# A change to a kernel

A Trainium2 kernel in Tile. Each change is traced through the code before it is run; then its result is given, and at the end why.

## The inputs

From the reference program:

~~~python
kernel_name = 'mk_conv_preact_d2_conv_nhwc192_392c75'
~~~

The reference program's inputs, by name, type and shape:

~~~text
x: float32 [8, 64, 64, 192]
L0_conv_in_proj_w: float32 [768, 192]
L0_conv_conv_w: float32 [384, 1, 3, 3]
L0_conv_conv_b: float32 [384]
L0_conv_x_proj_weight: float32 [2, 44, 384]
L0_conv_dt_projs_weight: float32 [2, 384, 12]
L0_conv_dt_projs_bias: float32 [2, 384]
L0_conv_A_logs: float32 [768, 16]
L0_conv_Ds: float32 [768]
L0_conv_ln_w: float32 [384]
L0_conv_ln_b: float32 [384]
L0_conv_out_proj_w: float32 [192, 384]
L1_conv_in_proj_w: float32 [768, 192]
L1_conv_conv_w: float32 [384, 1, 3, 3]
L1_conv_conv_b: float32 [384]
L1_conv_x_proj_weight: float32 [4, 128, 384]
L1_conv_dt_projs_weight: float32 [4, 384, 96]
L1_conv_dt_projs_bias: float32 [4, 384]
L1_conv_A_logs: float32 [1536, 16]
L1_conv_Ds: float32 [1536]
L1_conv_ln_gamma: float32 [384]
L1_conv_ln_beta: float32 [384]
L1_conv_out_proj_w: float32 [192, 384]
~~~

## The kernel

This version passes the check below.

~~~python
from contextlib import ExitStack
import concourse.bass as bass
import concourse.tile as tile
from concourse import mybir
from concourse.bass import ds
from concourse.masks import make_identity
from concourse._compat import with_exitstack
F32 = mybir.dt.float32
AF = mybir.ActivationFunctionType
ALU = mybir.AluOpType
PSUM = bass.MemoryType.PSUM
DRAM = bass.MemoryType.DRAM
P = 128
B = 8
H = 64
W = 64
L = H * W
C = 192
CP = 96
CT = 2
D = 384
DT = 3
NS = 16
T = 512
NCH = L // T
RB = T // W
GN_EPS = 1e-5
LN_EPS = 1e-5
L0_DIRS = [(False, False), (False, True)]
L1_DIRS = [(False, False), (True, False), (False, True), (True, True)]
def vss_layer(tc, name, x_src, x_dst, w, dirs, rank, gate, consts):
    nc = tc.nc
    ident, grp, mean_w, eps_gn, eps_ln = consts
    K = len(dirs)
    R = rank + 2 * NS
    with ExitStack() as ctx:
        wp = ctx.enter_context(tc.tile_pool(name=f"{name}_w", bufs=1))
        w_in = wp.tile([CP, CT, 2 * D], F32, name="w_in")
        nc.sync.dma_start(out=w_in, in_=w["in_proj"].rearrange("(t p) e -> p t e", p=CP))
        w_x = wp.tile([P, DT, K, R], F32, name="w_x")
        for k in range(K):
            nc.scalar.dma_start(
                out=w_x[:, :, k, :], in_=w["x_proj"][k].rearrange("(t p) r -> p t r", p=P)
            )
        w_dt = wp.tile([rank, K, D], F32, name="w_dt")
        nc.sync.dma_start(out=w_dt, in_=w["dt_w"].rearrange("k r d -> r k d"))
        w_out = wp.tile([P, DT, C], F32, name="w_out")
        nc.scalar.dma_start(out=w_out, in_=w["out_proj"].rearrange("(t p) c -> p t c", p=P))
        cw = wp.tile([P, DT, 9], F32, name="cw")
        nc.sync.dma_start(out=cw, in_=w["conv_w"])
        cb = wp.tile([P, DT], F32, name="cb")
        nc.sync.dma_start(out=cb, in_=w["conv_b"])
        dtb = wp.tile([P, K, DT], F32, name="dtb")
        nc.sync.dma_start(out=dtb, in_=w["dt_b"])
        lnw = wp.tile([P, DT], F32, name="lnw")
        nc.sync.dma_start(out=lnw, in_=w["ln_w"])
        lnb = wp.tile([P, DT], F32, name="lnb")
        nc.sync.dma_start(out=lnb, in_=w["ln_b"])
        dsk = wp.tile([P, K, DT], F32, name="dsk")
        nc.sync.dma_start(out=dsk, in_=w["Ds"])
        a_neg = wp.tile([P, K, DT, NS], F32, name="a_neg")
        nc.sync.dma_start(out=a_neg, in_=w["A_logs"])
        a_flat = a_neg.rearrange("p k t n -> p (k t n)")
        nc.scalar.activation(a_flat, a_flat, AF.Exp)
        nc.vector.tensor_scalar_mul(a_flat, a_flat, -1.0)
        dsum = wp.tile([P, DT], F32, name="dsum")
        nc.vector.tensor_add(dsum, dsk[:, 0, :], dsk[:, 1, :])
        for k in range(2, K):
            nc.vector.tensor_add(dsum, dsum, dsk[:, k, :])
        big = ctx.enter_context(tc.tile_pool(name=f"{name}_big", bufs=1))
        with tc.For_i(0, B, 1) as b:
            xb = x_src[ds(b, 1)].rearrange("o (t p) l -> p (o t) l", p=CP)
            ob = x_dst[ds(b, 1)].rearrange("o (t p) l -> p (o t) l", p=CP)
            xc = big.tile([P, DT, L], F32, name="xc")
            yacc = big.tile([P, DT, L], F32, name="yacc")
            gm = big.tile([CP, CT], F32, name="gm")
            grs = big.tile([CP, CT], F32, name="grs")
            st = big.tile([P, NS, DT], F32, name="st")
            with tc.tile_pool(name=f"{name}_a1", bufs=1) as a1, tc.tile_pool(
                name=f"{name}_a2", bufs=2
            ) as a2, tc.tile_pool(name=f"{name}_psa", bufs=3, space=PSUM) as psa, tc.tile_pool(
                name=f"{name}_psg", bufs=1, space=PSUM
            ) as psg:
                xt = a1.tile([CP, CT, L], F32, name="xt")
                for q in range(4):
                    eng = nc.sync if q % 2 == 0 else nc.scalar
                    eng.dma_start(
                        out=xt[:, :, q * (L // 4) : (q + 1) * (L // 4)],
                        in_=xb[:, :, q * (L // 4) : (q + 1) * (L // 4)],
                    )
                bst = a1.tile([CP, CT, NCH, 6], F32, name="bst")
                mv = a1.tile([CP, CT, 2], F32, name="mv")
                for c in range(NCH):
                    for t in range(CT):
                        nc.vector.bn_stats(bst[:, t, c, :], xt[:, t, c * T : (c + 1) * T])
                for t in range(CT):
                    nc.vector.bn_aggr(mv[:, t, :], bst[:, t, :, :].rearrange("p c s -> p (c s)"))
                pg = psg.tile([CP, CT], F32, name="pg")
                nc.tensor.matmul(pg, grp, mv[:, :, 0], start=True, stop=True)
                nc.vector.tensor_copy(gm, pg)
                dv = a1.tile([CP, CT], F32, name="dv")
                nc.vector.tensor_sub(dv, mv[:, :, 0], gm)
                nc.vector.tensor_mul(dv, dv, dv)
                nc.vector.tensor_add(dv, dv, mv[:, :, 1])
                pg2 = psg.tile([CP, CT], F32, name="pg2")
                nc.tensor.matmul(pg2, grp, dv, start=True, stop=True)
                gsd = a1.tile([CP, CT], F32, name="gsd")
                nc.scalar.activation(gsd, pg2, AF.Sqrt, bias=eps_gn[:CP])
                nc.vector.reciprocal(grs, gsd)
                for c in range(NCH):
                    for t in range(CT):
                        nc.vector.tensor_scalar(
                            xt[:, t, c * T : (c + 1) * T],
                            xt[:, t, c * T : (c + 1) * T],
                            gm[:, t : t + 1],
                            grs[:, t : t + 1],
                            ALU.subtract,
                            ALU.mult,
                        )
                for dt in range(DT):
                    pad = a2.tile([P, H + 2, W + 2], F32, name="pad")
                    nc.gpsimd.memset(pad[:, 0, :], 0.0)
                    nc.gpsimd.memset(pad[:, H + 1, :], 0.0)
                    nc.gpsimd.memset(pad[:, 1 : H + 1, 0:1], 0.0)
                    nc.gpsimd.memset(pad[:, 1 : H + 1, W + 1 : W + 2], 0.0)
                    diag = a2.tile([P, 9, P], F32, name="diag")
                    for s in range(9):
                        nc.gpsimd.tensor_scalar_mul(diag[:, s, :], ident, cw[:, dt, s : s + 1])
                    for c in range(NCH):
                        pi = psa.tile([P, T], F32, name="pi")
                        for t in range(CT):
                            nc.tensor.matmul(
                                pi,
                                w_in[:, t, dt * P : (dt + 1) * P],
                                xt[:, t, c * T : (c + 1) * T],
                                start=(t == 0),
                                stop=(t == CT - 1),
                            )
                        nc.vector.tensor_copy(
                            pad[:, 1 + c * RB : 1 + (c + 1) * RB, 1 : W + 1],
                            pi.rearrange("p (h w) -> p h w", w=W),
                        )
                    for c in range(NCH):
                        pc = psa.tile([P, T], F32, name="pc")
                        for s in range(9):
                            dy, dx = divmod(s, 3)
                            nc.tensor.matmul(
                                pc,
                                diag[:, s, :],
                                pad[:, c * RB + dy : (c + 1) * RB + dy, dx : dx + W],
                                start=(s == 0),
                                stop=(s == 8),
                            )
                        xcs = xc[:, dt, c * T : (c + 1) * T]
                        nc.scalar.activation(xcs, pc, AF.Silu, bias=cb[:, dt : dt + 1])
                        nc.gpsimd.tensor_scalar_mul(
                            yacc[:, dt, c * T : (c + 1) * T], xcs, dsum[:, dt : dt + 1]
                        )
            def part(tl, c, cols):
                if cols:
                    return tl.rearrange("p t (h w) -> p t w h", w=W)[:, :, c * RB : (c + 1) * RB, :]
                return tl.rearrange("p t (h w) -> p t h w", w=W)[:, :, c * RB : (c + 1) * RB, :]
            def split(tl):
                return tl.rearrange("p t (a b) -> p t a b", a=RB)
            with tc.tile_pool(name=f"{name}_b2", bufs=2) as b2, tc.tile_pool(
                name=f"{name}_b3", bufs=3
            ) as b3, tc.tile_pool(name=f"{name}_ps2", bufs=2, space=PSUM) as ps2, tc.tile_pool(
                name=f"{name}_ps1", bufs=1, space=PSUM
            ) as ps1:
                for k, (cols, rev) in enumerate(dirs):
                    order = range(NCH - 1, -1, -1) if rev else range(NCH)
                    last = 0 if rev else T - 1
                    for ci, c in enumerate(order):
                        xck = part(xc, c, cols)
                        pd = ps2.tile([P, T], F32, name="pd", tag="proj", bufs=1)
                        for dt in range(DT):
                            nc.tensor.matmul(
                                pd[:R],
                                w_x[:, dt, k, :],
                                xck[:, dt],
                                start=(dt == 0),
                                stop=(dt == DT - 1),
                            )
                        xdbl = b2.tile([R, T], F32, name="xdbl")
                        nc.scalar.copy(xdbl, pd[:R])
                        pos = b2.tile([P, DT, T], F32, name="pos", bufs=1)
                        ex = b2.tile([P, DT, T], F32, name="ex", tag="hc")
                        for dt in range(DT):
                            pt = ps2.tile([P, T], F32, name="pt", tag="proj", bufs=1)
                            nc.tensor.matmul(
                                pt,
                                w_dt[:, k, dt * P : (dt + 1) * P],
                                xdbl[:rank],
                                start=True,
                                stop=True,
                            )
                            bias = dtb[:, k, dt : dt + 1]
                            nc.scalar.activation(ex[:, dt], pt, AF.Abs, bias=bias)
                            nc.vector.tensor_scalar(pos[:, dt], pt, bias, 0.0, ALU.add, ALU.max)
                        nc.scalar.activation(ex, ex, AF.Exp, scale=-1.0)
                        delta = b2.tile([P, DT, T], F32, name="delta")
                        du = b2.tile([P, DT, T], F32, name="du")
                        nc.gpsimd.tensor_scalar_add(du, ex, 1.0)
                        nc.scalar.activation(delta, du, AF.Ln)
                        nc.vector.scalar_tensor_tensor(
                            du, du, 1.0, ex, ALU.subtract, ALU.subtract
                        )
                        nc.vector.tensor_sub(delta, delta, du)
                        nc.gpsimd.tensor_add(delta, delta, pos)
                        nc.gpsimd.tensor_mul(split(du), split(delta), xck)
                        py = ps1.tile([P, DT, T], F32, name="py")
                        for n in range(NS):
                            pb = ps2.tile([P, T], F32, name="pb", bufs=1)
                            rb = rank + n
                            nc.tensor.matmul(
                                pb,
                                ident[:R, rb : rb + 1].to_broadcast([R, P]),
                                xdbl,
                                start=True,
                                stop=True,
                            )
                            pcb = ps2.tile([P, T], F32, name="pcb", tag="proj", bufs=1)
                            rc = rank + NS + n
                            nc.tensor.matmul(
                                pcb,
                                ident[:R, rc : rc + 1].to_broadcast([R, P]),
                                xdbl,
                                start=True,
                                stop=True,
                            )
                            cs = b2.tile([P, T], F32, name="cs")
                            nc.scalar.copy(cs, pcb)
                            da = b2.tile([P, DT, T], F32, name="da")
                            for dt in range(DT):
                                nc.scalar.activation(
                                    da[:, dt],
                                    delta[:, dt],
                                    AF.Exp,
                                    scale=a_neg[:, k, dt, n : n + 1],
                                )
                            hb = b3.tile([P, DT, T], F32, name="hb")
                            xb_ = ps1.tile([P, DT, T], F32, name="xb_")
                            nc.vector.tensor_mul(
                                xb_, du, pb.unsqueeze(1).to_broadcast([P, DT, T])
                            )
                            for dt in range(DT):
                                h, a, v = hb[:, dt], da[:, dt], xb_[:, dt]
                                if rev:
                                    h, a, v = h[:, ::-1], a[:, ::-1], v[:, ::-1]
                                init = 0.0 if ci == 0 else st[:, n, dt : dt + 1]
                                nc.vector.tensor_tensor_scan(h, a, v, init, ALU.mult, ALU.add)
                            if ci < NCH - 1:
                                nc.gpsimd.tensor_copy(st[:, n, :], hb[:, :, last])
                            hc = b2.tile([P, DT, T], F32, name="hc", tag="hc")
                            nc.gpsimd.tensor_mul(hc, hb, cs.unsqueeze(1).to_broadcast([P, DT, T]))
                            for dt in range(DT):
                                nc.tensor.matmul(
                                    py[:, dt],
                                    ident,
                                    hc[:, dt],
                                    start=(n == 0),
                                    stop=(n == NS - 1),
                                )
                        yk = part(yacc, c, cols)
                        nc.vector.tensor_add(yk, yk, split(py))
            with tc.tile_pool(name=f"{name}_c2", bufs=2) as c2, tc.tile_pool(
                name=f"{name}_psz", bufs=2, space=PSUM
            ) as psz, tc.tile_pool(name=f"{name}_pso", bufs=1, space=PSUM) as pso:
                for c in range(NCH):
                    sl = slice(c * T, (c + 1) * T)
                    xr = c2.tile([CP, CT, T], F32, name="xr")
                    nc.sync.dma_start(out=xr, in_=xb[:, :, sl])
                    xn = c2.tile([CP, CT, T], F32, name="xn")
                    for t in range(CT):
                        nc.vector.tensor_scalar(
                            xn[:, t],
                            xr[:, t],
                            gm[:, t : t + 1],
                            grs[:, t : t + 1],
                            ALU.subtract,
                            ALU.mult,
                        )
                    g = c2.tile([P, DT, T], F32, name="g")
                    for dt in range(DT):
                        pz = psz.tile([P, T], F32, name="pz")
                        for t in range(CT):
                            nc.tensor.matmul(
                                pz,
                                w_in[:, t, D + dt * P : D + (dt + 1) * P],
                                xn[:, t],
                                start=(t == 0),
                                stop=(t == CT - 1),
                            )
                        nc.scalar.activation(g[:, dt], pz, gate)
                    pm = psz.tile([P, T], F32, name="pm")
                    for dt in range(DT):
                        nc.tensor.matmul(
                            pm, mean_w, yacc[:, dt, sl], start=(dt == 0), stop=(dt == DT - 1)
                        )
                    yn = c2.tile([P, DT, T], F32, name="yn")
                    nc.vector.tensor_sub(
                        yn, yacc[:, :, sl], pm.unsqueeze(1).to_broadcast([P, DT, T])
                    )
                    sq = c2.tile([P, DT, T], F32, name="sq")
                    nc.gpsimd.tensor_mul(sq, yn, yn)
                    pv = pso.tile([P, T], F32, name="pv")
                    for dt in range(DT):
                        nc.tensor.matmul(
                            pv, mean_w, sq[:, dt], start=(dt == 0), stop=(dt == DT - 1)
                        )
                    rs = c2.tile([P, T], F32, name="rs")
                    nc.scalar.activation(rs, pv, AF.Sqrt, bias=eps_ln)
                    nc.vector.reciprocal(rs, rs)
                    nc.vector.tensor_mul(yn, yn, rs.unsqueeze(1).to_broadcast([P, DT, T]))
                    for dt in range(DT):
                        nc.vector.tensor_scalar(
                            yn[:, dt],
                            yn[:, dt],
                            lnw[:, dt : dt + 1],
                            lnb[:, dt : dt + 1],
                            ALU.mult,
                            ALU.add,
                        )
                    nc.gpsimd.tensor_mul(yn, yn, g)
                    po = pso.tile([CP, CT, T], F32, name="po")
                    for t in range(CT):
                        for dt in range(DT):
                            nc.tensor.matmul(
                                po[:, t],
                                w_out[:, dt, t * CP : (t + 1) * CP],
                                yn[:, dt],
                                start=(dt == 0),
                                stop=(dt == DT - 1),
                            )
                    ot = c2.tile([CP, CT, T], F32, name="ot")
                    nc.vector.tensor_add(ot, xr, po)
                    nc.sync.dma_start(out=ob[:, :, sl], in_=ot)
@with_exitstack
def two_vss_layers(ctx, tc, x, grp_d, w0, w1, out):
    nc = tc.nc
    cp = ctx.enter_context(tc.tile_pool(name="const", bufs=1))
    ident = cp.tile([P, P], F32, name="ident")
    make_identity(nc, ident)
    mean_w = cp.tile([P, P], F32, name="mean_w")
    nc.vector.memset(mean_w, 1.0 / D)
    eps_gn = cp.tile([P, 1], F32, name="eps_gn")
    nc.vector.memset(eps_gn, GN_EPS)
    eps_ln = cp.tile([P, 1], F32, name="eps_ln")
    nc.vector.memset(eps_ln, LN_EPS)
    grp = cp.tile([CP, CP], F32, name="grp")
    nc.sync.dma_start(out=grp, in_=grp_d)
    consts = (ident, grp, mean_w, eps_gn, eps_ln)
    dp = ctx.enter_context(tc.tile_pool(name="dram", bufs=1, space=DRAM))
    mid = dp.tile([B, C, L], F32, name="mid")
    vss_layer(tc, "l0", x, mid, w0, L0_DIRS, 12, AF.Gelu, consts)
    vss_layer(tc, "l1", mid, out, w1, L1_DIRS, 96, AF.Silu, consts)
def kernel(**inputs):
    import numpy as np
    import concourse.bacc as bacc
    from concourse.bass_utils import run_bass_kernel_spmd
    def by_part(a, lead):
        a = a.reshape(a.shape[:lead] + (DT, P) + a.shape[lead + 1 :])
        return np.moveaxis(a, lead + 1, 0)
    arrays = {}
    arrays["x"] = np.asarray(inputs["x"]).reshape(B, L, C).transpose(0, 2, 1)
    group = C // 32
    arrays["grp"] = np.kron(np.eye(CP // group), np.full((group, group), 1.0 / group)).astype(np.float32)
    layers = (("L0_conv_", 2, "ln_w", "ln_b"), ("L1_conv_", 4, "ln_gamma", "ln_beta"))
    for i, (pre, K, lw, lb) in enumerate(layers):
        g = lambda n: np.asarray(inputs[pre + n])
        laid = {
            "in_proj": g("in_proj_w").T,
            "x_proj": g("x_proj_weight").transpose(0, 2, 1),
            "dt_w": g("dt_projs_weight").transpose(0, 2, 1),
            "out_proj": g("out_proj_w").T,
            "conv_w": by_part(g("conv_w").reshape(D, 9), 0),
            "conv_b": by_part(g("conv_b"), 0),
            "dt_b": by_part(g("dt_projs_bias"), 1),
            "ln_w": by_part(g(lw), 0),
            "ln_b": by_part(g(lb), 0),
            "Ds": by_part(g("Ds").reshape(K, D), 1),
            "A_logs": by_part(g("A_logs").reshape(K, D, NS), 1),
        }
        arrays.update({f"l{i}_{n}": a for n, a in laid.items()})
    arrays = {n: np.ascontiguousarray(a) for n, a in arrays.items()}
    nc = bacc.Bacc("TRN2", target_bir_lowering=False, num_devices=1)
    aps = {
        n: nc.dram_tensor(n, a.shape, mybir.dt.from_np(a.dtype), kind="ExternalInput").ap()
        for n, a in arrays.items()
    }
    out = nc.dram_tensor("out", (B, C, L), F32, kind="ExternalOutput").ap()
    w0, w1 = ({n[3:]: a for n, a in aps.items() if n.startswith(p)} for p in ("l0_", "l1_"))
    with tile.TileContext(nc) as tc:
        two_vss_layers(tc, aps["x"], aps["grp"], w0, w1, out)
    r = run_bass_kernel_spmd(nc, [arrays], core_ids=[0])
    return r.results[0]["out"].transpose(0, 2, 1).reshape(B, H, W, C)
~~~

## The check

Each version is built for the chip and then run in the instruction-level simulator with its race detector on. The run must end, and the outputs must be finite and agree with the reference within bounds. A version can fail by a data race, a semaphore race, a deadlock, NaN or inf, wrong values, a read of memory that it has not written, or a refusal by the build. The simulator fills memory that was never written with NaN and refuses most reads of bytes that still belong to an earlier tile. Tile gives a tile its slot at its first write; tiles of one tag take their slots in the order in which the code first writes them, while other ready work may be reordered; a deadlock over slots is found when the kernel is built. The race detector takes semaphore waits and drains, with what follows from them, as order. Queue order serves between TensorE's matmuls and transposes, except in the row-tile case below; on another engine it does not order a compute instruction's write after an earlier compute instruction's read, whatever the distance. It also counts as data races, when nothing orders them, two engines on one PSUM bank and 32-partition quadrant, reads included; two matmuls from different row tiles of one tiling mode into one bank and quadrant; and two Pool instructions in which different Q7 cores both read or both write the same 16 partitions, the cores being counted from each operand's start partition. A wait on an engine's compute instruction covers its earlier compute instructions. Most reads of SBUF or PSUM bytes last written under another tensor's name are refused, padding included.

## Change 1, to the kernel above

~~~diff
--- before.py
+++ after.py
@@ -24,15 +24,36 @@
 T = 512
 NCH = L // T
 RB = T // W
+Q = 32
+NQ = P // Q
+G = 64
+GC = T // (2 * G)
+S = 2 * G + 2
+NP = NS // 2
 GN_EPS = 1e-5
 LN_EPS = 1e-5
 L0_DIRS = [(False, False), (False, True)]
-L1_DIRS = [(False, False), (True, False), (False, True), (True, True)]
-def vss_layer(tc, name, x_src, x_dst, w, dirs, rank, gate, consts):
+L1_DIRS = [(True, False), (True, True), (False, True), (False, False)]
+L1_ORDER = [1, 3, 2, 0]
+def softplus(nc, out, in_, bias):
+    nc.scalar.activation(out, in_, AF.Softplus, bias=bias)
+def block_diag(nc, out, w, x, dt, first, last):
+    for i in range(NQ):
+        j = (i + dt) % NQ
+        nc.tensor.matmul(
+            out[j * Q : (j + 1) * Q, dt],
+            w[i * Q : (i + 1) * Q],
+            x[i * Q : (i + 1) * Q],
+            start=first,
+            stop=last,
+            tile_position=(i * Q, j * Q),
+        )
+def vss_layer(tc, name, x_src, x_dst, w, dirs, rank, row_b, gate, consts, dram):
     nc = tc.nc
-    ident, grp, mean_w, eps_gn, eps_ln = consts
+    ident, mask, grp, mean_w, eps_gn, eps_ln = consts
+    xcd, yrow, ycol, cscr, dgd = dram
     K = len(dirs)
-    R = rank + 2 * NS
+    R = row_b + 2 * NS
     with ExitStack() as ctx:
         wp = ctx.enter_context(tc.tile_pool(name=f"{name}_w", bufs=1))
         w_in = wp.tile([CP, CT, 2 * D], F32, name="w_in")
@@ -67,18 +88,25 @@
         nc.vector.tensor_add(dsum, dsk[:, 0, :], dsk[:, 1, :])
         for k in range(2, K):
             nc.vector.tensor_add(dsum, dsum, dsk[:, k, :])
-        big = ctx.enter_context(tc.tile_pool(name=f"{name}_big", bufs=1))
+        skip = wp.tile([P, DT, Q], F32, name="skip")
+        taps = wp.tile([P, DT, 9, Q], F32, name="taps")
+        for dt in range(DT):
+            nc.vector.tensor_scalar_mul(skip[:, dt, :], mask, dsum[:, dt : dt + 1])
+            for s in range(9):
+                nc.vector.tensor_scalar_mul(taps[:, dt, s, :], mask, cw[:, dt, s : s + 1])
+        gp = ctx.enter_context(tc.tile_pool(name=f"{name}_g", bufs=1))
         with tc.For_i(0, B, 1) as b:
             xb = x_src[ds(b, 1)].rearrange("o (t p) l -> p (o t) l", p=CP)
             ob = x_dst[ds(b, 1)].rearrange("o (t p) l -> p (o t) l", p=CP)
-            xc = big.tile([P, DT, L], F32, name="xc")
-            yacc = big.tile([P, DT, L], F32, name="yacc")
-            gm = big.tile([CP, CT], F32, name="gm")
-            grs = big.tile([CP, CT], F32, name="grs")
-            st = big.tile([P, NS, DT], F32, name="st")
+            xcv = xcd.rearrange("(t p) l -> p t l", p=P)
+            yrv = yrow.rearrange("(t p) l -> p t l", p=P)
+            ycv = ycol.rearrange("(t p) l -> p t l", p=P)
+            gm = gp.tile([CP, CT], F32, name="gm")
+            grs = gp.tile([CP, CT], F32, name="grs")
+            st = gp.tile([P, DT, 2, NP], F32, name="st")
             with tc.tile_pool(name=f"{name}_a1", bufs=1) as a1, tc.tile_pool(
                 name=f"{name}_a2", bufs=2
-            ) as a2, tc.tile_pool(name=f"{name}_psa", bufs=3, space=PSUM) as psa, tc.tile_pool(
+            ) as a2, tc.tile_pool(name=f"{name}_psa", bufs=2, space=PSUM) as psa, tc.tile_pool(
                 name=f"{name}_psg", bufs=1, space=PSUM
             ) as psg:
                 xt = a1.tile([CP, CT, L], F32, name="xt")
@@ -95,17 +123,16 @@
                         nc.vector.bn_stats(bst[:, t, c, :], xt[:, t, c * T : (c + 1) * T])
                 for t in range(CT):
                     nc.vector.bn_aggr(mv[:, t, :], bst[:, t, :, :].rearrange("p c s -> p (c s)"))
-                pg = psg.tile([CP, CT], F32, name="pg")
-                nc.tensor.matmul(pg, grp, mv[:, :, 0], start=True, stop=True)
-                nc.vector.tensor_copy(gm, pg)
+                pg = psg.tile([CP, 2, CT], F32, name="pg")
+                nc.tensor.matmul(pg[:, 0], grp, mv[:, :, 0], start=True, stop=True)
+                nc.vector.tensor_copy(gm, pg[:, 0])
                 dv = a1.tile([CP, CT], F32, name="dv")
                 nc.vector.tensor_sub(dv, mv[:, :, 0], gm)
                 nc.vector.tensor_mul(dv, dv, dv)
                 nc.vector.tensor_add(dv, dv, mv[:, :, 1])
-                pg2 = psg.tile([CP, CT], F32, name="pg2")
-                nc.tensor.matmul(pg2, grp, dv, start=True, stop=True)
+                nc.tensor.matmul(pg[:, 1], grp, dv, start=True, stop=True)
                 gsd = a1.tile([CP, CT], F32, name="gsd")
-                nc.scalar.activation(gsd, pg2, AF.Sqrt, bias=eps_gn[:CP])
+                nc.scalar.activation(gsd, pg[:, 1], AF.Sqrt, bias=eps_gn[:CP])
                 nc.vector.reciprocal(grs, gsd)
                 for c in range(NCH):
                     for t in range(CT):
@@ -117,17 +144,14 @@
                             ALU.subtract,
                             ALU.mult,
                         )
-                for dt in range(DT):
-                    pad = a2.tile([P, H + 2, W + 2], F32, name="pad")
-                    nc.gpsimd.memset(pad[:, 0, :], 0.0)
-                    nc.gpsimd.memset(pad[:, H + 1, :], 0.0)
-                    nc.gpsimd.memset(pad[:, 1 : H + 1, 0:1], 0.0)
-                    nc.gpsimd.memset(pad[:, 1 : H + 1, W + 1 : W + 2], 0.0)
-                    diag = a2.tile([P, 9, P], F32, name="diag")
-                    for s in range(9):
-                        nc.gpsimd.tensor_scalar_mul(diag[:, s, :], ident, cw[:, dt, s : s + 1])
-                    for c in range(NCH):
-                        pi = psa.tile([P, T], F32, name="pi")
+                pad = a1.tile([P, DT, H + 2, W + 2], F32, name="pad")
+                nc.gpsimd.memset(pad[:, :, 0, :], 0.0)
+                nc.gpsimd.memset(pad[:, :, H + 1, :], 0.0)
+                nc.gpsimd.memset(pad[:, :, 1 : H + 1, 0:1], 0.0)
+                nc.gpsimd.memset(pad[:, :, 1 : H + 1, W + 1 : W + 2], 0.0)
+                def project(c):
+                    for dt in range(DT):
+                        pi = psg.tile([P, T], F32, name="pi")
                         for t in range(CT):
                             nc.tensor.matmul(
                                 pi,
@@ -137,132 +161,186 @@
                                 stop=(t == CT - 1),
                             )
                         nc.vector.tensor_copy(
-                            pad[:, 1 + c * RB : 1 + (c + 1) * RB, 1 : W + 1],
+                            pad[:, dt, 1 + c * RB : 1 + (c + 1) * RB, 1 : W + 1],
                             pi.rearrange("p (h w) -> p h w", w=W),
                         )
-                    for c in range(NCH):
-                        pc = psa.tile([P, T], F32, name="pc")
-                        for s in range(9):
-                            dy, dx = divmod(s, 3)
-                            nc.tensor.matmul(
+                project(0)
+                for c in range(NCH):
+                    if c + 1 < NCH:
+                        project(c + 1)
+                    pc = psa.tile([P, DT, T], F32, name="pc")
+                    for s in range(9):
+                        dy, dx = divmod(s, 3)
+                        for dt in range(DT):
+                            block_diag(
+                                nc,
                                 pc,
-                                diag[:, s, :],
-                                pad[:, c * RB + dy : (c + 1) * RB + dy, dx : dx + W],
-                                start=(s == 0),
-                                stop=(s == 8),
-                            )
-                        xcs = xc[:, dt, c * T : (c + 1) * T]
-                        nc.scalar.activation(xcs, pc, AF.Silu, bias=cb[:, dt : dt + 1])
-                        nc.gpsimd.tensor_scalar_mul(
-                            yacc[:, dt, c * T : (c + 1) * T], xcs, dsum[:, dt : dt + 1]
-                        )
-            def part(tl, c, cols):
-                if cols:
-                    return tl.rearrange("p t (h w) -> p t w h", w=W)[:, :, c * RB : (c + 1) * RB, :]
-                return tl.rearrange("p t (h w) -> p t h w", w=W)[:, :, c * RB : (c + 1) * RB, :]
-            def split(tl):
-                return tl.rearrange("p t (a b) -> p t a b", a=RB)
-            with tc.tile_pool(name=f"{name}_b2", bufs=2) as b2, tc.tile_pool(
-                name=f"{name}_b3", bufs=3
-            ) as b3, tc.tile_pool(name=f"{name}_ps2", bufs=2, space=PSUM) as ps2, tc.tile_pool(
-                name=f"{name}_ps1", bufs=1, space=PSUM
-            ) as ps1:
+                                taps[:, dt, s, :],
+                                pad[:, dt, c * RB + dy : (c + 1) * RB + dy, dx : dx + W],
+                                dt,
+                                s == 0,
+                                s == 8,
+                            )
+                    xo = a2.tile([P, DT, T], F32, name="xo")
+                    for dt in range(DT):
+                        nc.scalar.activation(xo[:, dt], pc[:, dt], AF.Silu, bias=cb[:, dt : dt + 1])
+                    nc.sync.dma_start(out=xcv[:, :, c * T : (c + 1) * T], in_=xo)
+            with tc.tile_pool(name=f"{name}_s2", bufs=2) as s2, tc.tile_pool(
+                name=f"{name}_psy", bufs=1, space=PSUM
+            ) as psy, tc.tile_pool(name=f"{name}_psh", bufs=2, space=PSUM) as psh:
+                def view(tl, cols):
+                    if cols:
+                        return tl.rearrange("p t (h w) -> p t w h", w=RB)
+                    return tl.rearrange("p t (h w) -> p t h w", w=W)
+                def load(tl, src, c, across):
+                    if across:
+                        for dt in range(DT):
+                            nc.sync.dma_start(
+                                out=tl[:, dt].rearrange("p (a b) -> p a b", b=RB),
+                                in_=src[:, dt].rearrange("p (a b) -> p a b", b=W)[
+                                    :, :, c * RB : (c + 1) * RB
+                                ],
+                            )
+                    else:
+                        nc.sync.dma_start(out=tl, in_=src[:, :, c * T : (c + 1) * T])
+                steps = []
                 for k, (cols, rev) in enumerate(dirs):
                     order = range(NCH - 1, -1, -1) if rev else range(NCH)
+                    for ci, c in enumerate(order):
+                        steps.append((k, cols, rev, ci, c))
+                def prologue(i):
+                    k, cols, rev, ci, c = steps[i]
+                    slot = i % 2
+                    x_k = s2.tile([P, DT, T], F32, name="x_k")
+                    load(x_k, xcv, c, cols)
+                    xv = view(x_k, cols)
+                    pd = psy.tile([P, T], F32, name="pd", tag="m")
+                    for dt in range(DT):
+                        nc.tensor.matmul(
+                            pd[:R], w_x[:, dt, k, :], xv[:, dt], start=(dt == 0), stop=(dt == DT - 1)
+                        )
+                    xdbl = s2.tile([R, T], F32, name="xdbl", bufs=1)
+                    nc.scalar.copy(xdbl, pd[:R])
+                    for n in range(2):
+                        nc.sync.dma_start(
+                            out=bass.AP(
+                                dgd[slot].tensor,
+                                dgd[slot].offset + n,
+                                [[T * S, NP], [S, T]],
+                            ),
+                            in_=xdbl[row_b + n * NP : row_b + (n + 1) * NP],
+                        )
+                    nc.sync.dma_start(out=cscr[slot], in_=xdbl[row_b + NS : row_b + 2 * NS, :])
+                    delta = s2.tile([P, DT, T], F32, name="delta")
+                    for dt in range(DT):
+                        pt = psy.tile([P, T], F32, name="pt", tag="m")
+                        nc.tensor.matmul(
+                            pt, w_dt[:, k, dt * P : (dt + 1) * P], xdbl[:rank], start=True, stop=True
+                        )
+                        softplus(nc, delta[:, dt], pt, dtb[:, k, dt : dt + 1])
+                    du = s2.tile([P, DT, T], F32, name="du", bufs=1)
+                    dut = s2.tile([P, DT, GC, P], F32, name="dut")
+                    for dt in range(DT):
+                        nc.gpsimd.tensor_mul(
+                            du[:, dt].rearrange("p (g r j) -> p r g j", r=2, j=G),
+                            delta[:, dt].rearrange("p (r g j) -> p r g j", r=2, j=G),
+                            xv[:, dt].rearrange("p (r g) j -> p r g j", r=2),
+                        )
+                        pq = psy.tile([P, GC, P], F32, name="pq", tag="m")
+                        for g in range(GC):
+                            nc.tensor.transpose(pq[:, g], du[:, dt, g * P : (g + 1) * P], ident)
+                        nc.scalar.copy(dut[:, dt], pq)
+                    return slot, xv, delta, dut
+                ready = prologue(0)
+                for i, (k, cols, rev, ci, c) in enumerate(steps):
+                    slot, xv, delta, dut = ready
+                    y_p = None
+                    if k > 0:
+                        across = dirs[k - 1][0] != cols
+                        y_t = s2.tile([P, DT, T], F32, name="y_t", bufs=1)
+                        load(y_t, ycv if dirs[k - 1][0] else yrv, c, across)
+                        y_p = view(y_t, across)
                     last = 0 if rev else T - 1
-                    for ci, c in enumerate(order):
-                        xck = part(xc, c, cols)
-                        pd = ps2.tile([P, T], F32, name="pd", tag="proj", bufs=1)
-                        for dt in range(DT):
-                            nc.tensor.matmul(
-                                pd[:R],
-                                w_x[:, dt, k, :],
-                                xck[:, dt],
-                                start=(dt == 0),
-                                stop=(dt == DT - 1),
-                            )
-                        xdbl = b2.tile([R, T], F32, name="xdbl")
-                        nc.scalar.copy(xdbl, pd[:R])
-                        pos = b2.tile([P, DT, T], F32, name="pos", bufs=1)
-                        ex = b2.tile([P, DT, T], F32, name="ex", tag="hc")
-                        for dt in range(DT):
-                            pt = ps2.tile([P, T], F32, name="pt", tag="proj", bufs=1)
-                            nc.tensor.matmul(
-                                pt,
-                                w_dt[:, k, dt * P : (dt + 1) * P],
-                                xdbl[:rank],
-                                start=True,
-                                stop=True,
-                            )
-                            bias = dtb[:, k, dt : dt + 1]
-                            nc.scalar.activation(ex[:, dt], pt, AF.Abs, bias=bias)
-                            nc.vector.tensor_scalar(pos[:, dt], pt, bias, 0.0, ALU.add, ALU.max)
-                        nc.scalar.activation(ex, ex, AF.Exp, scale=-1.0)
-                        delta = b2.tile([P, DT, T], F32, name="delta")
-                        du = b2.tile([P, DT, T], F32, name="du")
-                        nc.gpsimd.tensor_scalar_add(du, ex, 1.0)
-                        nc.scalar.activation(delta, du, AF.Ln)
-                        nc.vector.scalar_tensor_tensor(
-                            du, du, 1.0, ex, ALU.subtract, ALU.subtract
-                        )
-                        nc.vector.tensor_sub(delta, delta, du)
-                        nc.gpsimd.tensor_add(delta, delta, pos)
-                        nc.gpsimd.tensor_mul(split(du), split(delta), xck)
-                        py = ps1.tile([P, DT, T], F32, name="py")
-                        for n in range(NS):
-                            pb = ps2.tile([P, T], F32, name="pb", bufs=1)
-                            rb = rank + n
-                            nc.tensor.matmul(
-                                pb,
-                                ident[:R, rb : rb + 1].to_broadcast([R, P]),
-                                xdbl,
-                                start=True,
-                                stop=True,
-                            )
-                            pcb = ps2.tile([P, T], F32, name="pcb", tag="proj", bufs=1)
-                            rc = rank + NS + n
-                            nc.tensor.matmul(
-                                pcb,
-                                ident[:R, rc : rc + 1].to_broadcast([R, P]),
-                                xdbl,
-                                start=True,
-                                stop=True,
-                            )
-                            cs = b2.tile([P, T], F32, name="cs")
-                            nc.scalar.copy(cs, pcb)
-                            da = b2.tile([P, DT, T], F32, name="da")
-                            for dt in range(DT):
+                    py = psy.tile([P, DT, T], F32, name="py")
+                    late = []
+                    for m in range(NP):
+                        dg = s2.tile([P, GC, G * 2], F32, name="dg", bufs=4)
+                        for r in range(2):
+                            nc.sync.dma_start(
+                                out=dg[r * G : (r + 1) * G],
+                                in_=dgd[slot][m, r]
+                                .rearrange("(g s) -> g s", g=GC)[:, : G * G * 2]
+                                .rearrange("g (p j) -> p g j", p=G),
+                            )
+                        cr = s2.tile([P, 2, T], F32, name="cr", bufs=3)
+                        nc.sync.dma_start(
+                            out=cr,
+                            in_=cscr[slot].rearrange("(n m) t -> m n t", m=NP)[m : m + 1].to_broadcast([P, 2, T]),
+                        )
+                        h = s2.tile([P, DT, 2, T], F32, name="h")
+                        hc = s2.tile([P, DT, 2, T], F32, name="hc")
+                        for dt in range(DT):
+                            hb = psh.tile([P, 2, T], F32, name="hb")
+                            hv = hb.rearrange("p r (g j) -> p r g j", g=GC)
+                            for g in range(GC):
+                                for r in range(2):
+                                    nc.tensor.matmul(
+                                        hv[:, r, g],
+                                        dut[r * G : (r + 1) * G, dt, g],
+                                        dg[r * G : (r + 1) * G, g],
+                                        start=True,
+                                        stop=True,
+                                        tile_position=(r * G, 0),
+                                    )
+                            da = s2.tile([P, 2, T], F32, name="da", bufs=3)
+                            for n in range(2):
                                 nc.scalar.activation(
-                                    da[:, dt],
+                                    da[:, n],
                                     delta[:, dt],
                                     AF.Exp,
-                                    scale=a_neg[:, k, dt, n : n + 1],
+                                    scale=a_neg[:, k, dt, m + n * NP : m + n * NP + 1],
                                 )
-                            hb = b3.tile([P, DT, T], F32, name="hb")
-                            xb_ = ps1.tile([P, DT, T], F32, name="xb_")
-                            nc.vector.tensor_mul(
-                                xb_, du, pb.unsqueeze(1).to_broadcast([P, DT, T])
-                            )
-                            for dt in range(DT):
-                                h, a, v = hb[:, dt], da[:, dt], xb_[:, dt]
+                            for n in range(2):
+                                o, a = h[:, dt, n], da[:, n]
+                                v = hb.rearrange("p r (j n) -> p n (r j)", n=2)[:, n]
                                 if rev:
-                                    h, a, v = h[:, ::-1], a[:, ::-1], v[:, ::-1]
-                                init = 0.0 if ci == 0 else st[:, n, dt : dt + 1]
-                                nc.vector.tensor_tensor_scan(h, a, v, init, ALU.mult, ALU.add)
-                            if ci < NCH - 1:
-                                nc.gpsimd.tensor_copy(st[:, n, :], hb[:, :, last])
-                            hc = b2.tile([P, DT, T], F32, name="hc", tag="hc")
-                            nc.gpsimd.tensor_mul(hc, hb, cs.unsqueeze(1).to_broadcast([P, DT, T]))
-                            for dt in range(DT):
+                                    o, a, v = o[:, ::-1], a[:, ::-1], v[:, ::-1]
+                                init = 0.0 if ci == 0 else st[:, dt, n, m : m + 1]
+                                nc.vector.tensor_tensor_scan(o, a, v, init, ALU.mult, ALU.add)
+                            nc.gpsimd.tensor_mul(hc[:, dt], h[:, dt], cr)
+                            if dt == 1:
+                                for f in late:
+                                    f()
+                                late = []
+                        if ci < NCH - 1:
+                            nc.scalar.copy(st[:, :, :, m], h[:, :, :, last])
+                        def reduce(m=m, hc=hc):
+                            for n in range(2):
+                                for dt in range(DT):
+                                    block_diag(nc, py, mask, hc[:, dt, n], dt, m == 0 and n == 0, False)
+                        late.append(reduce)
+                        if m == 1 and i + 1 < len(steps):
+                            ready = prologue(i + 1)
+                    for f in late:
+                        f()
+                    if k == 0:
+                        for dt in range(DT):
+                            block_diag(nc, py, skip[:, dt], xv[:, dt], dt, False, True)
+                    else:
+                        for dt in range(DT):
+                            for j in range(NQ):
+                                jj = slice(j * Q, (j + 1) * Q)
                                 nc.tensor.matmul(
-                                    py[:, dt],
-                                    ident,
-                                    hc[:, dt],
-                                    start=(n == 0),
-                                    stop=(n == NS - 1),
+                                    py[jj, dt],
+                                    mask[jj],
+                                    y_p[jj, dt],
+                                    start=False,
+                                    stop=True,
+                                    tile_position=(j * Q, j * Q),
                                 )
-                        yk = part(yacc, c, cols)
-                        nc.vector.tensor_add(yk, yk, split(py))
+                    y_o = s2.tile([P, DT, T], F32, name="y_o", bufs=1)
+                    nc.scalar.copy(y_o, py)
+                    nc.sync.dma_start(out=(ycv if cols else yrv)[:, :, c * T : (c + 1) * T], in_=y_o)
             with tc.tile_pool(name=f"{name}_c2", bufs=2) as c2, tc.tile_pool(
                 name=f"{name}_psz", bufs=2, space=PSUM
             ) as psz, tc.tile_pool(name=f"{name}_pso", bufs=1, space=PSUM) as pso:
@@ -270,6 +348,8 @@
                     sl = slice(c * T, (c + 1) * T)
                     xr = c2.tile([CP, CT, T], F32, name="xr")
                     nc.sync.dma_start(out=xr, in_=xb[:, :, sl])
+                    yc = c2.tile([P, DT, T], F32, name="yc")
+                    nc.scalar.dma_start(out=yc, in_=yrv[:, :, sl])
                     xn = c2.tile([CP, CT, T], F32, name="xn")
                     for t in range(CT):
                         nc.vector.tensor_scalar(
@@ -294,13 +374,9 @@
                         nc.scalar.activation(g[:, dt], pz, gate)
                     pm = psz.tile([P, T], F32, name="pm")
                     for dt in range(DT):
-                        nc.tensor.matmul(
-                            pm, mean_w, yacc[:, dt, sl], start=(dt == 0), stop=(dt == DT - 1)
-                        )
+                        nc.tensor.matmul(pm, mean_w, yc[:, dt], start=(dt == 0), stop=(dt == DT - 1))
                     yn = c2.tile([P, DT, T], F32, name="yn")
-                    nc.vector.tensor_sub(
-                        yn, yacc[:, :, sl], pm.unsqueeze(1).to_broadcast([P, DT, T])
-                    )
+                    nc.vector.tensor_sub(yn, yc, pm.unsqueeze(1).to_broadcast([P, DT, T]))
                     sq = c2.tile([P, DT, T], F32, name="sq")
                     nc.gpsimd.tensor_mul(sq, yn, yn)
                     pv = pso.tile([P, T], F32, name="pv")
@@ -341,6 +417,10 @@
     cp = ctx.enter_context(tc.tile_pool(name="const", bufs=1))
     ident = cp.tile([P, P], F32, name="ident")
     make_identity(nc, ident)
+    mask = cp.tile([P, Q], F32, name="mask")
+    nc.vector.tensor_add(mask, ident[:, 0:Q], ident[:, Q : 2 * Q])
+    nc.vector.tensor_add(mask, mask, ident[:, 2 * Q : 3 * Q])
+    nc.vector.tensor_add(mask, mask, ident[:, 3 * Q : 4 * Q])
     mean_w = cp.tile([P, P], F32, name="mean_w")
     nc.vector.memset(mean_w, 1.0 / D)
     eps_gn = cp.tile([P, 1], F32, name="eps_gn")
@@ -349,11 +429,23 @@
     nc.vector.memset(eps_ln, LN_EPS)
     grp = cp.tile([CP, CP], F32, name="grp")
     nc.sync.dma_start(out=grp, in_=grp_d)
-    consts = (ident, grp, mean_w, eps_gn, eps_ln)
+    consts = (ident, mask, grp, mean_w, eps_gn, eps_ln)
     dp = ctx.enter_context(tc.tile_pool(name="dram", bufs=1, space=DRAM))
     mid = dp.tile([B, C, L], F32, name="mid")
-    vss_layer(tc, "l0", x, mid, w0, L0_DIRS, 12, AF.Gelu, consts)
-    vss_layer(tc, "l1", mid, out, w1, L1_DIRS, 96, AF.Silu, consts)
+    xcd = dp.tile([D, L], F32, name="xcd")
+    yrow = dp.tile([D, L], F32, name="yrow")
+    ycol = dp.tile([D, L], F32, name="ycol")
+    cscr = [dp.tile([NS, T], F32, name=f"cscr{i}") for i in range(2)]
+    dgd = [dp.tile([NP, 2, T // 2 * S], F32, name=f"dgd{i}") for i in range(2)]
+    with tc.tile_pool(name="zero", bufs=1) as zp:
+        zero = zp.tile([P, T * S // P], F32, name="zero")
+        nc.vector.memset(zero, 0.0)
+        for d in dgd:
+            for n in range(NP):
+                nc.sync.dma_start(out=d[n].rearrange("r (p x) -> (r p) x", p=P // 2), in_=zero)
+    dram = (xcd, yrow, ycol, cscr, dgd)
+    vss_layer(tc, "l0", x, mid, w0, L0_DIRS, 12, 32, AF.Gelu, consts, dram)
+    vss_layer(tc, "l1", mid, out, w1, L1_DIRS, 96, 96, AF.Silu, consts, dram)
 def kernel(**inputs):
     import numpy as np
     import concourse.bacc as bacc
@@ -361,25 +453,36 @@
     def by_part(a, lead):
         a = a.reshape(a.shape[:lead] + (DT, P) + a.shape[lead + 1 :])
         return np.moveaxis(a, lead + 1, 0)
+    def turned(times):
+        r = np.arange(D).reshape(DT, NQ, Q)
+        return np.concatenate([np.roll(r[dt], times * dt, axis=0).reshape(-1) for dt in range(DT)])
+    rx, ry = turned(1), turned(2)
     arrays = {}
-    arrays["x"] = np.asarray(inputs["x"]).reshape(B, L, C).transpose(0, 2, 1)
+    arrays["x"] = np.asarray(inputs["x"]).reshape(-1, L, C)[:B].transpose(0, 2, 1)
     group = C // 32
     arrays["grp"] = np.kron(np.eye(CP // group), np.full((group, group), 1.0 / group)).astype(np.float32)
-    layers = (("L0_conv_", 2, "ln_w", "ln_b"), ("L1_conv_", 4, "ln_gamma", "ln_beta"))
-    for i, (pre, K, lw, lb) in enumerate(layers):
+    layers = (
+        ("L0_conv_", 2, 12, 32, [0, 1], "ln_w", "ln_b"),
+        ("L1_conv_", 4, 96, 96, L1_ORDER, "ln_gamma", "ln_beta"),
+    )
+    for i, (pre, K, rank, row_b, ko, lw, lb) in enumerate(layers):
         g = lambda n: np.asarray(inputs[pre + n])
+        xp = g("x_proj_weight")[ko][:, :, rx].transpose(0, 2, 1)
+        x_proj = np.zeros((K, D, row_b + 2 * NS), np.float32)
+        x_proj[:, :, :rank] = xp[:, :, :rank]
+        x_proj[:, :, row_b:] = xp[:, :, rank:]
         laid = {
-            "in_proj": g("in_proj_w").T,
-            "x_proj": g("x_proj_weight").transpose(0, 2, 1),
-            "dt_w": g("dt_projs_weight").transpose(0, 2, 1),
-            "out_proj": g("out_proj_w").T,
+            "in_proj": np.concatenate([g("in_proj_w")[:D], g("in_proj_w")[D:][ry]]).T,
+            "x_proj": x_proj,
+            "dt_w": g("dt_projs_weight")[ko][:, rx].transpose(0, 2, 1),
+            "out_proj": g("out_proj_w").T[ry],
             "conv_w": by_part(g("conv_w").reshape(D, 9), 0),
-            "conv_b": by_part(g("conv_b"), 0),
-            "dt_b": by_part(g("dt_projs_bias"), 1),
-            "ln_w": by_part(g(lw), 0),
-            "ln_b": by_part(g(lb), 0),
-            "Ds": by_part(g("Ds").reshape(K, D), 1),
-            "A_logs": by_part(g("A_logs").reshape(K, D, NS), 1),
+            "conv_b": by_part(g("conv_b")[rx], 0),
+            "dt_b": by_part(g("dt_projs_bias")[ko][:, rx], 1),
+            "ln_w": by_part(g(lw)[ry], 0),
+            "ln_b": by_part(g(lb)[ry], 0),
+            "Ds": by_part(g("Ds").reshape(K, D)[ko][:, rx], 1),
+            "A_logs": by_part(g("A_logs").reshape(K, D, NS)[ko][:, rx], 1),
         }
         arrays.update({f"l{i}_{n}": a for n, a in laid.items()})
     arrays = {n: np.ascontiguousarray(a) for n, a in arrays.items()}
~~~

### Trace

1. Hunks in order.
- Constants: Q=32, NQ=4, G=64, GC=4, S=130, NP=8; `L1_DIRS` reordered; new `softplus` (`AF.Softplus`) and `block_diag` (32×32 tiles at `(i*Q, j*Q)`); R = row_b+32.
- `big` removed; `skip`, `taps`, pool `gp`; `xc` and `yacc` move to DRAM `xcd`, `yrow`, `ycol`.
- `psa` bufs 2; `pg` holds both statistics; `pad` covers all dt; `pi` moves to `psg`; `pc` is [P,3,512]; `xo` is stored to `xcv`.
- Scan: pools `s2`, `psy`, `psh`; `prologue` writes `dgd`, `cscr`, `delta`, `du`, `dut`; `hb` comes from 64-row tiles; deferred `reduce` into `py`; `y_o` stored.
- Output phase reads `yc` from `yrv`.
- `mask`, DRAM tiles, zeroing of `dgd`.
- Host: permutations `rx`, `ry`, order `ko`, padded `x_proj`.

2. PSUM banks. Phase A: `pc` 3×2=6, `pg` 1, `pi` 1: 8. Scan: tag `m` 1, `py` 3, `hb` 2×2=4: 8. Both equal the 8 banks.

3. SBUF in the scan, per partition in KiB: `x_k` 12, `xdbl` 2, `delta` 12, `du` 6, `dut` 12, `y_t` 6, `dg` 8, `cr` 12, `h` 24, `hc` 24, `da` 12, `y_o` 6: 136. Layer-1 weights are about 26. Phase A: `xt` 32, `pad` 3×66×66×4 = 52272 bytes, `xo` 12. Far below 208.

4. Row tiles in `block_diag`: can two row tiles meet in one bank and quadrant? The bank is dt, the quadrant is j=(i+dt)%4. For dt=0 row tiles 0..3 write quadrants 0,1,2,3; dt=1: 1,2,3,0; dt=2: 2,3,0,1. For a fixed bank, each quadrant always receives row tile i=(j-dt)%4, over all nine taps and all `reduce` calls. No pair arises among these calls, and `start` at s==0 clears each quadrant once.

5. The closing matmuls on `py`. For k==0, `block_diag(nc, py, skip[:, dt], xv[:, dt], dt, False, True)` keeps the mapping of step 4. For k>0 the code writes `py[jj, dt]` with `tile_position=(j * Q, j * Q)`: row tile j into quadrant j of bank dt. For dt=0 that equals the `reduce` row tile. For dt=1, quadrant 0 was written by `reduce` from row tile 3 and is now written from row tile 0; for dt=2, quadrant 0 had row tile 2. Both are 32×32 tiles, so the tiling mode is the same.

6. Is anything ordering them? `for f in late: f()` issues the m=7 `reduce`, ending with n=1, dt=0,1,2; the closing matmuls follow directly on TensorE. They wait on the `y_t` DMA, which was issued at the top of the step and depends only on earlier steps (`bufs=1` slot of the previous step, previous `y_o` stores). No path leads from this step's `reduce` to that DMA. Tile gives two TensorE instructions on one tile queue order only. The Trainium skill, PSUM — Partial Sum Buffer, states that different row tiles cannot write one bank at once, that software must synchronise them, and that two such writes of one tiling mode into one bank and quadrant raise a collision. A later TensorE wait that covers the m=7 `reduce` would need another engine to depend on it; only `nc.scalar.copy(y_o, py)` does, and it comes after. The pair is unordered, first at layer 0, b=0, step i=8 (k=1, c=7), bank dt=1.

7. `hb` row tiles: `hv[:, r, g]` lies in bank r, written from row tile `r * G` alone. Reuse of a slot by a later `hb` waits on the VectorE scans and keeps the same mapping. Clean.

8. `dgd` addressing. Zeroing: `d[n]` is 2×33280, viewed as 128×520, matching `zero` [128, 512×130/128=520]. The write puts B row m+8n, token t, at m·66560 + 130t + n; the largest is 7·66560+66430+1 < 8·66560. The read takes half r, group g at offset 8320g, element p·128+j. Token t=256r+64g+p sits at 8320g+130p+n = row p, column 2p+n; p=63 gives 8191 < 8192. A diagonal, with the rest zero from the start. Each descriptor count is 512 per row, well under the limit.

9. `du` layout. `du` index g·128+r·64+j takes `delta` index r·256+g·64+j, and `xv` row r·4+g, column j, the same token. After the transpose `dut` partition r·64+j is that token. `hv[:, r, g]` column 2j+n gives du·B; `"p r (j n) -> p n (r j)"` yields index r·256+g·64+j with step 2, and r merges since 256×2=512. State m+8n agrees in `a_neg` and `cr`.

10. Partition starts on `xdbl`: DMA reads at `row_b` 32 or 96 (+8, +16); R is 64 or 128; the matmul reads `xdbl[:rank]` from partition 0. In bounds.

11. Slots with `prologue(i + 1)` at m==1. `x_k`, `delta`, `dut` have two slots: step i holds one, step i+1 the other, freed by step i-1. `dgd[slot]` alternates. `hc` has two slots: `reduce(m-1)` is issued at dt==1 of m, before `hc` of m+1 is written. `h` is freed by the GpSimd multiply and the `st` copy. `py` waits on the `y_o` copy. No cycle appears.

12. DRAM reads. Layer 0: k=1 loads `yrv` chunk c written at k=0. Layer 1: k=0 writes `ycv`, k=1 rereads it straight, k=2 loads it with `across` and writes `yrv`, k=3 ends in `yrv`, which the output phase reads. `view(y_t, True)` of w-major data sliced to 8 rows gives token h·64+w. `ycol` is never read before written.

13. Permutations. `np.roll` by dt places channel block i at i+dt, as the convolution does: `rx`. The `reduce` rotates again: `ry`. `skip` uses `Ds` in `rx` on `xv` and rotates to `ry`; the stored y is already `ry` and is added unrotated, which is the reason for step 5's mapping. `conv_w` stays unpermuted, matching `pad`. `L1_ORDER` [1,3,2,0] matches the new directions.

14. `AF.Softplus` is new; the Trainium skill does not say whether the function has a table. A refusal there would come first, but no printed line shows it.

15. Weighing. Space, indices, slots and values close. The unsynchronised change of row tile on `py` for dt=1 and dt=2 at k>0 is present on every schedule and is counted as a data race. The open risk ahead of it is a build refusal of `AF.Softplus` or of a strided DMA. The forecast is a PSUM row-tile race at layer 0, direction 1.

Verdict before the run: it fails with a data race (chance of passing: 22 in 100).

### Result

The version failed with a data race.

~~~text
PsumBankConflict: PSUM bank conflict (core 0): PE WRITE(py_6723) and the earlier PE WRITE(py_6723) both use PSUM bank 2, partitions 0-31, and nothing orders them: the earlier instruction is PE instruction #4645 and engine PE is only synchronized with PE instructions through #4622. PSUM collision: two Tensor Engine matmuls from different row tiles (stationary operands at SBUF partitions 96 and 0, tiling mode 32x32) write the same PSUM bank quadrant (partitions 0-31 and 0-31) without ordering. The PE array runs different row tiles of one tiling mode concurrently; on trn2 this is NRT error 1004 (PSUM_COLLISION) at 4 or more fp32 columns per matmul and silently wrong sums at 1-2 columns.
Prior Instruction I-7379 :  PE Matmult out=[dt.float32@py_6723_set+512:[[1536, 32], [1, 512]]] in=[dt.float32@hc_7289_set+296448:[[3072, 32], [1, 512]], dt.float32@mask_63_set+3072:[[32, 32], [1, 32]]] start_tensor_calc=False stop_tensor_calc=False tile_size=(32, 32) tile_position=(96, 0) 
Current Instruction I-7388 :  PE Matmult out=[dt.float32@py_6723_set+512:[[1536, 32], [1, 512]]] in=[dt.float32@y_t_6721_set+512:[[1536, 32], [1, 512]], dt.float32@mask_63_set:[[32, 32], [1, 32]]] start_tensor_calc=False stop_tensor_calc=True tile_size=(32, 32) tile_position=(0, 0) 
~~~

## Trying a fix

Steps 5 and 6 found it. `py_6723` is `py`; prior I-7379 is `reduce` on `hc`, `tile_position=(96, 0)`; current I-7388 is the closing matmul on `y_t`, position (0, 0). Offset 512 is dt=1, bank 2. The repair adds `y_p` on VectorE, leaving one row tile per quadrant.

~~~diff
--- before.py
+++ after.py
@@ -318,5 +318,13 @@
                             for n in range(2):
                                 for dt in range(DT):
-                                    block_diag(nc, py, mask, hc[:, dt, n], dt, m == 0 and n == 0, False)
+                                    block_diag(
+                                        nc,
+                                        py,
+                                        mask,
+                                        hc[:, dt, n],
+                                        dt,
+                                        m == 0 and n == 0,
+                                        k > 0 and m == NP - 1 and n == 1,
+                                    )
                         late.append(reduce)
                         if m == 1 and i + 1 < len(steps):
@@ -324,21 +332,15 @@
                     for f in late:
                         f()
+                    y_o = s2.tile([P, DT, T], F32, name="y_o", bufs=1)
                     if k == 0:
                         for dt in range(DT):
                             block_diag(nc, py, skip[:, dt], xv[:, dt], dt, False, True)
+                        nc.scalar.copy(y_o, py)
                     else:
-                        for dt in range(DT):
-                            for j in range(NQ):
-                                jj = slice(j * Q, (j + 1) * Q)
-                                nc.tensor.matmul(
-                                    py[jj, dt],
-                                    mask[jj],
-                                    y_p[jj, dt],
-                                    start=False,
-                                    stop=True,
-                                    tile_position=(j * Q, j * Q),
-                                )
-                    y_o = s2.tile([P, DT, T], F32, name="y_o", bufs=1)
-                    nc.scalar.copy(y_o, py)
+                        nc.vector.tensor_add(
+                            y_o.rearrange("p t (a b) -> p t a b", a=RB),
+                            py.rearrange("p t (a b) -> p t a b", a=RB),
+                            y_p,
+                        )
                     nc.sync.dma_start(out=(ycv if cols else yrv)[:, :, c * T : (c + 1) * T], in_=y_o)
             with tc.tile_pool(name=f"{name}_c2", bufs=2) as c2, tc.tile_pool(
~~~

Within a step only `block_diag` now writes `py`, with one row tile per bank and quadrant, and VectorE reads `py` after a wait on TensorE. The add takes one PSUM input, and its 8 by 64 views match `y_p`. PSUM and SBUF totals stay the same. The remaining risk is a fault in layer 1's column loads or the `dgd` traffic that the first race hid; it weighs moderately. Chance of passing: 78 in 100.

The patched version passed the check.

The pass bears out the cause: with the closing matmuls gone, `block_diag` alone writes `py` in a step, and no second fault appeared; the patched version was not run on a chip. The patch cures the fault, giving up the addition of y on TensorE. Loading `y_t` turned by dt quadrants and closing through `block_diag` looks possible too, but is untried. The new `stop` flag was not tested alone, so its need is not proven.

## Why change 1 failed

The rule comes from the message, and the Trainium skill, PSUM — Partial Sum Buffer, agrees with it: different row tiles of one tiling mode may not write one bank and quadrant without synchronisation. The base kernel's `py[:, dt]` matmuls used the full `ident`, one row tile, so queue order sufficed.

A chip is exposed as well: at 512 columns an overlap raises error 1004; not run on a chip.

The trace in hindsight. Steps 5 and 6 decided it. Step 6 overstates one point: besides `nc.scalar.copy(y_o, py)`, the GpSimd write that reuses the `hc` slot in the next step also depends on the last `reduce`, but it too comes later in the code, so the finding stands. The results settle the doubts of steps 14 and 15: the build refused neither `AF.Softplus` nor the strided DMAs, and the patched version passed with both. Step 8's remark on descriptor counts holds however the DMA is split: eight rows of 512 single elements are 4,096 runs, under 65,535 even on one engine. The message does not print the layer or step; layer 0, k=1 is likely.

To carry over. When an accumulation group in PSUM is built from tiled matmuls, list the row tile that writes each bank and quadrant for every matmul of the group, the closing one included. Where the row tile that writes one bank and quadrant changes within one tiling mode, the later matmul needs a wait or an explicit drain that covers the earlier one, because queue order does not cover it.
